# Macaron transformer block: mixture-of-experts feed-forwards around segment attention

A Trainium2 kernel in raw Bass, and a series of changes to it. Each change is traced through the code, then its result is given.

Each of the five engines gets its own instruction stream. `program` emits the same schedule on the four compute engines: a lead-in, a loop over `groups - 1`, and a closing part, while the sync engine moves the inputs and outputs. One pass of the loop runs two feed-forwards of 36 slots (nine experts of four column blocks) and one attention of 38 slots. Normalisation, routing and residual adds are cut into `PREP` and `FINISH` steps that run beside those slots through `beside`. Weights and activations are split into high and low float32r parts and multiplied by `split3`. Every order between engines comes from counting semaphores such as `hid_silu`, `down_done`, `side_made` and `side_used`, and buffers such as `h_hi`, `stats`, `rstd` and `x_hat` are reused.

## The inputs

The reference program's inputs, by name, type and shape:

~~~text
L0_attn_seq: float32 [8, 256, 128]
L0_attn_g_norm: float32 [128]
L0_attn_W_qkv: float32 [128, 3072]
L0_attn_W_out: float32 [1024, 128]
L0_attn_pm: float32 [2, 16, 16, 64]
L0_ffn_shared_w1: float32 [512, 128]
L0_ffn_shared_w2: float32 [128, 512]
L0_ffn_experts_w1: float32 [8, 512, 128]
L0_ffn_experts_w2: float32 [8, 128, 512]
L0_ffn_gate_w: float32 [8, 128]
~~~

## The kernel

This version passes the check below. Parts that the changes do not touch are left out, as marked.

~~~python
from contextlib import ExitStack
import concourse.bass as bass
from concourse import mybir
F32 = mybir.dt.float32
F32R = mybir.dt.float32r
BF16 = mybir.dt.bfloat16
ALU = mybir.AluOpType
ACT = mybir.ActivationFunctionType
AX_X = mybir.AxisListType.X
P = 128
N = 512
NT = N // P
HEADS, DH, SEG, PM = 16, 64, 64, 16
HP = HEADS // 2
PAIRS = HP * NT
KEYS = P + PM
OWN = (0, P + 2 * PM)
PERSISTENT = slice(P, P + 2 * PM)
EXPERTS = 8
FE = 1 + EXPERTS
FJ = 4
FC = FE * FJ
LN_EPS = 1e-5
RMS_EPS = 2.0 ** -23
MASKED = -1e30
QK_COLS = 3 * DH
Q_AT = 2 * FE
K_AT = Q_AT + HP * QK_COLS // N
V_AT = K_AT + HP * QK_COLS // N
OUT_AT = V_AT + 2
BLOCKS = OUT_AT + 2
STAGES = 8
LAG = 3
ACT_HI, POOL_HI = (0, 3), (1, 2)
GATES_AT = 2
SR = 4
HR = 3
PR = 3
LEAD = 6
UNITS = 4 * HP
TAIL = LAG + 1
HEAD = 4
T_LAG, AV_LAG = 2, 3
O_LAG = NT - 1 + AV_LAG
W_LAG = O_LAG + 3
ACT_NORMS = UNITS - LEAD
SLOTS = NT * (HP - 1) + W_LAG + 1
PREP = {"stats": 0, "variance": 1, "rstd": 1, "x_hat": 3, "x_hat_rest": 4, "transpose": 8, "split": 8,
        "logits": 12, "copy": 12, "compare": 13, "ties": 14, "rank": 15, "chosen": 15, "centre": 16,
        "tanh": 17, "gates": 17, "gates_t": 21, "gates_split": 21}
ROWS = range(PREP["logits"])
PREP_END = PREP["gates_split"] + 1
FINISH = {"transpose": 0, "add": 0}
def macaron(nc, x_in, weights, gate_w, g_norm, pm_k, pm_v, rotary, x_out):
    groups = x_in.shape[0] - 1
    ctx = ExitStack()
    with ctx:
        def sb(name, shape, dt=F32):
            return ctx.enter_context(nc.sbuf_tensor(name, shape, dt))
        def sem(name):
            return ctx.enter_context(nc.semaphore(name))
        w_hi = sb("w_hi", [P, BLOCKS * N], F32R)
        w_lo = sb("w_lo", [P, BLOCKS * N], F32R)
        values = sb("values", [P, NT, HEADS * DH])
        k_diag = [sb(f"k_diag{i}", [P, NT, 2 * KEYS]) for i in range(2)]
# ... lines 66 to 99 left out
        pmv_sb = sb("pmv_sb", [96, HP, P], F32R)
        stats = sb("stats", [P, NT, 6])
        mean_vars = [sb(f"mean_var{i}", [P, NT, 2]) for i in range(2)]
        rstd = sb("rstd", [P, 2, NT])
        minus_half = sb("minus_half", [P, NT])
        logits = sb("logits", [P, NT, EXPERTS])
        top8 = sb("top8", [P, NT, EXPERTS])
        cmp_ge, cmp_gt = (x_hat[:, i:i + NT // 2, :].rearrange("p a (b e j) -> p (a b) e j", e=EXPERTS, j=EXPERTS)
                          for i in (0, NT // 2))
        rank = sb("rank", [P, NT, EXPERTS])
        top_sum = sb("top_sum", [P, NT, 1])
        centred = sb("centred", [P, NT, EXPERTS])
        tanhs = sb("tanhs", [P, NT, EXPERTS])
        gates = sb("gates", [P, NT, EXPERTS])
        neg_max = sb("neg_max", [P, 4, 2])
        row_sum = sb("row_sum", [P, 4, 2])
        row_inv = sb("row_inv", [P, 4, 2])
        warm = sb("warm", [P, 1])
        bank = [ctx.enter_context(nc.psum_tensor(f"bank{i}", [P, N], F32)) for i in range(8)]
        side = bank[7]
        ld_x, ld_gate, ld_small, ld_pmv, st_out = sem("ld_x"), sem("ld_gate"), sem("ld_small"), sem("ld_pmv"), sem("st_out")
        ld_w = [sem(f"ld_w{i}") for i in range(STAGES)]
        split_hi, split_lo = sem("split_hi"), sem("split_lo")
        consts_pool, consts_act, consts_dve, pool_self = sem("consts_pool"), sem("consts_act"), sem("consts_dve"), sem("pool_self")
        hid_made, hid_silu, hid_hi_act, hid_hi_pool, hid_lo = (
            sem("hid_made"), sem("hid_silu"), sem("hid_hi_act"), sem("hid_hi_pool"), sem("hid_lo"))
        down_done, y_used, gcols_made, gcols_copied, acc_added = (
            sem("down_done"), sem("y_used"), sem("gcols_made"), sem("gcols_copied"), sem("acc_added"))
        side_made, side_used = sem("side_made"), sem("side_used")
        passed = sem("passed")
        stats_ready, rstd_ready, xhat_ready, norm_hi_ready = (
            sem("stats_ready"), sem("rstd_ready"), sem("xhat_ready"), sem("norm_hi_ready"))
        prep_self, norm_self, centred_ready, tanh_ready, gates_ready, gates_hi_ready = (
            sem("prep_self"), sem("norm_self"), sem("centred_ready"), sem("tanh_ready"), sem("gates_ready"), sem("gates_hi_ready"))
        v_made, v_copied, proj_made, rot_mul, q_ready, k_ready, k_added, rstd_self = (
            sem("v_made"), sem("v_copied"), sem("proj_made"), sem("rot_mul"), sem("q_ready"), sem("k_ready"),
# ... lines 136 to 139 left out
        t_made, t_copied, norm_done, av_done = (
            sem("t_made"), sem("t_copied"), sem("norm_done"), sem("av_done"))
        o_hi, o_lo, wout_done, yatt_copied = sem("o_hi"), sem("o_lo"), sem("wout_done"), sem("yatt_copied")
        def w1(part, e, j):
            return part[:, 2 * e * N + j * P:2 * e * N + (j + 1) * P]
        def w2(part, e, j):
            return part[:, (2 * e + 1) * N + j * P:(2 * e + 1) * N + (j + 1) * P]
        def y_bank(e, f, role):
            odd = f % 2 if isinstance(f, int) else 1 - role // 2
            return bank[4 + (e + odd) % 2][:]
        def wait(eng, s, value):
            if not isinstance(value, int) or value > 0:
                eng.wait_ge(s, value)
        def wait_apart(eng, *waits):
            for s, v in waits:
                wait(eng, s, v)
            eng.sem_inc(passed, 1)
        def program(eng, ffn_slot, ffn, attention, prep, finish, start):
            start()
            prep(ROWS, role=0, n=0, r=0, m=0, src=x1, loads=1)
            def beside_lead_in(slot):
                at = PREP["logits"] + 2 * slot
                prep(range(at, min(at + 2, PREP_END)), role=0, n=0, r=0, m=0, src=x1, loads=1)
            ffn(beside_lead_in, f=0, role=0, m=0, before=None, splits=True)
            for c in range(FC, FC + TAIL):
                ffn_slot(c, f=0, role=0)
            finish(None, role=0, m=3, count=0, g=0)
            prep(None, role=1, n=1, r=0, m=4, src=x2)
            def beside_first_attention(slot):
                prep(slot - 3, role=0, n=2, r=1, m=5, src=x1, loads=2)
            attention(a=0, m=4, beside=beside_first_attention, before=None, then=dict(f=1, role=0, m=5))
            with eng.Fori(0, groups - 1) as g:
                def beside_first_ffn(slot):
                    finish(slot - 4, role=1, m=10 * g + 8, count=g, g=g)
                    prep(slot - 7, role=2, n=3 * g + 3, r=2 * g + 2, m=10 * g + 9, src=x3)
                ffn(beside_first_ffn, f=2 * g + 1, role=0, m=10 * g + 5, before="attention", attentions=g + 1)
                def beside_second_ffn(slot):
                    finish(slot - 5, role=0, m=10 * g + 12, count=2 * g + 1, g=g)
                    prep(slot - 7, role=1, n=3 * g + 4, r=g + 1, m=10 * g + 13, src=x2)
                    prep(slot - 13, role=0, n=3 * g + 5, r=2 * g + 3, m=10 * g + 14, src=x1, loads=g + 3)
                ffn(beside_second_ffn, f=2 * g + 2, role=2, m=10 * g + 9, before=dict(f=2 * g + 1, role=0))
                def beside_attention(slot):
                    finish(slot - 4, role=2, m=10 * g + 17, count=2 * g + 2, g=g)
                attention(a=g + 1, m=10 * g + 13, beside=beside_attention, before=dict(f=2 * g + 2, role=2),
                          then=dict(f=2 * g + 3, role=0, m=10 * g + 14))
            g = groups - 1
            finish(None, role=1, m=10 * g + 8, count=g, g=g)
            prep(None, role=2, n=3 * g + 3, r=2 * g + 2, m=10 * g + 9, src=x3)
            ffn(None, f=2 * g + 1, role=2, m=10 * g + 9, before=None, unused=HEAD)
            for c in range(FC, FC + TAIL):
                ffn_slot(c, f=2 * g + 1, role=2, unused=HEAD)
            finish(None, role=2, m=10 * g + 12, count=2 * g + 1, g=g)
        def steps_of(slot, schedule):
            slots = range(PREP_END) if slot is None else slot if isinstance(slot, range) else [slot]
            return [step for step, at in schedule.items() if at in slots]
        block = ctx.enter_context(nc.Block())
        @block.sync
        def _(sp):
            sp.sem_inc(st_out, 16)
            sp.dma_start(x1[:], x_in[0]).then_inc(ld_x, 16)
            sp.dma_start(gate_raw[:], gate_w).then_inc(ld_gate, 16)
            for b, blk in enumerate(split_order()):
                slot = b % (STAGES - 2)
                if b == blocks_before(1):
                    sp.dma_start(x_hat_stage(values), pm_v).then_inc(ld_pmv, 16)
                    for dst, src in ((g_col[:], g_norm), (pmk_sb[:], pm_k), (tables[:], rotary)):
                        sp.dma_start(dst, src).then_inc(ld_small, 16)
                if b >= STAGES - 2:
                    sp.wait_ge(split_lo, b - (STAGES - 2) + 1)
                sp.dma_start(stage(values, slot), weights[:, blk * N:(blk + 1) * N]).then_inc(ld_w[slot], 16)
            sp.wait_ge(side_used, 4)
            sp.dma_start(x1[:], x_in[1]).then_inc(ld_x, 16)
            with sp.Fori(0, groups - 1) as g:
                wait_apart(sp, (side_used, 10 * g + 13))
                sp.dma_start(x1[:], x_in[2:][g]).then_inc(ld_x, 16)
                wait_apart(sp, (side_used, 10 * g + 18))
                sp.dma_start(x_out[g], x3[:]).then_inc(st_out, 16)
# ... lines 217 to 221 left out
        def _(pe):
            def split3(out, lhs_hi, lhs_lo, rhs_hi, rhs_lo, start, stop):
                nc.tensor.matmul(out, lhs_hi, rhs_hi, start=start, stop=False)
                nc.tensor.matmul(out, lhs_hi, rhs_lo, start=False, stop=False)
                return nc.tensor.matmul(out, lhs_lo, rhs_hi, start=False, stop=stop)
            def start():
                pe.wait_ge(consts_pool, 1)
            def first_product(c, f, role, m, unused=0):
                if c == 0:
                    pe.wait_ge(side_used, m + 1)
                e, j = divmod(c, FJ)
                wait(pe, hid_silu, FC * f + unused + c - 3)
                split3(bank[c % 4][:], w1(w_hi, e, j), w1(w_lo, e, j), norm_hi[role][:],
                       norm_lo[role][:], True, True).then_inc(hid_made, 1)
            def spread_gates(e, f, role, m, attentions):
                if e == 1:
                    pe.wait_ge(side_used, m + 3)
                    if attentions is not None:
                        pe.wait_ge(yatt_copied, attentions)
                wait(pe, gcols_copied, EXPERTS * f + e - 1)
                nc.tensor.matmul(bank[6][:], pick[:, e - 1:e].broadcast_to([DH, P]),
                                 gates_t[role // 2][:], start=True, stop=True).then_inc(gcols_made, 1)
            def ffn_slot(c, f, role, m=None, begun=0, attentions=None, unused=0, splits=False):
                if splits and c < FC and c % FJ == 0:
                    pe.wait_ge(split_lo, blocks_before(c // FJ + 1))
                if FJ <= c < FC and c % FJ == GATES_AT:
                    spread_gates(c // FJ, f, role, m, attentions)
                if begun <= c < FC:
                    first_product(c, f, role, m, unused)
                if LAG <= c < FC + LAG:
                    d = c - LAG
                    e, j = divmod(d, FJ)
                    if j == 0:
                        wait(pe, y_used, FE * f + e - 1)
                    pe.wait_ge(hid_lo, FC * f + d + 1)
                    split3(y_bank(e, f, role), w2(w_hi, e, j), w2(w_lo, e, j), h_hi[:, d % HR, :],
                           h_lo[:, d % HR, :], j == 0, j == FJ - 1).then_inc(down_done, 1)
            def ffn(beside, f, role, m, before, attentions=None, unused=0, splits=False):
                for c in range(FC):
                    ffn_slot(c, f, role, m, HEAD if before == "attention" else 0, attentions, unused, splits)
                    if isinstance(before, dict) and c < TAIL:
                        ffn_slot(FC + c, **before)
                    if beside:
                        beside(c)
            def attention(a, m, beside, before, then):
                xh, xl = norm_hi[1], norm_lo[1]
                pe.wait_ge(side_used, m + 1)
# ... lines 269 to 280 left out
                def project(w):
# ... lines 282 to 285 left out
                    parts = [x[:, at:at + P] for x in (w_hi, w_lo)]
                    split3(bank[w % 2][:], *parts, xh[:], xl[:], True, True).then_inc(proj_made, 1)
                def scores(s):
                    hp, p = divmod(s, NT)
# ... lines 290 to 322 left out
                def times_w_out(hp):
                    pe.wait_ge(o_lo, HP * a + hp + 1)
                    cols = slice(OUT_AT * N + hp * P, OUT_AT * N + (hp + 1) * P)
                    split3(bank[6][:], w_hi[:, cols], w_lo[:, cols], h_hi[:, hp % 2, :], h_lo[:, hp % 2, :],
                           hp == 0, hp == HP - 1).then_inc(wout_done, 1)
                if before:
                    pe.wait_ge(hid_silu, FC * (before["f"] + 1))
# ... lines 330 to 335 left out
                for s in range(SLOTS):
# ... lines 337 to 348 left out
                    beside(s)
            def prep(slot, role, n, r, m, src, loads=None):
                for step in steps_of(slot, PREP):
                    if step == "transpose":
                        pe.wait_ge(xhat_ready, n + 1)
                        wait(pe, side_used, m)
                        for t in range(NT):
                            last = nc.tensor.transpose(side[:, t * P:(t + 1) * P], x_hat[:, t, :], ident[:])
                        last.then_inc(side_made, 1)
                    if step == "logits" and role != 1:
                        pe.wait_ge(side_used, m + 1)
                        if isinstance(n, int):
                            pe.wait_ge(consts_dve, 1)
                        for t in range(NT):
                            rows = slice(t * P, (t + 1) * P)
                            last = split3(side[:, t * EXPERTS:(t + 1) * EXPERTS], norm_hi[role][:, rows],
                                          norm_lo[role][:, rows], gate_hi[:], gate_lo[:], True, True)
                        last.then_inc(side_made, 1)
                    if step == "gates_t" and role != 1:
                        pe.wait_ge(gates_ready, r + 1)
                        pe.wait_ge(side_used, m + 2)
                        for t in range(NT):
                            last = nc.tensor.transpose(side[0:EXPERTS, t * P:(t + 1) * P], gates[:, t, :], ident[:])
                        last.then_inc(side_made, 1)
            def finish(slot, role, m, count, g):
                for step in steps_of(slot, FINISH):
                    if step == "transpose":
                        if role == 1:
                            pe.wait_ge(yatt_copied, count + 1)
                        else:
                            pe.wait_ge(acc_added, EXPERTS * (count + 1))
                        pe.wait_ge(side_used, m)
                        for t in range(NT):
                            last = nc.tensor.transpose(side[:, t * P:(t + 1) * P], acc[:, t * P:(t + 1) * P], ident[:])
                        last.then_inc(side_made, 1)
            program(nc.tensor, ffn_slot, ffn, attention, prep, finish, start)
        @block.scalar
        def _(act):
            def split_block(b, blk):
                slot = b % (STAGES - 2)
                act.wait_ge(ld_w[slot], 16 * (b // (STAGES - 2) + 1))
                nc.scalar.activation(w_hi[:, blk * N:(blk + 1) * N], stage(values, slot), ACT.Copy).then_inc(split_hi, 1)
            order = split_order()
            def start():
                for b in range(blocks_before(1)):
                    split_block(b, order[b])
                act.wait_ge(ld_gate, 16)
                nc.scalar.activation(gate_hi[:], gate_raw[:], ACT.Copy).then_inc(consts_act, 1)
                act.wait_ge(consts_pool, 2)
                nc.scalar.activation(pick[:], pick_raw[:], ACT.Copy)
                act.wait_ge(ld_pmv, 16)
                nc.scalar.activation(pmv_sb[:], x_hat_stage(values), ACT.Copy).then_inc(consts_act, 1)
                act.wait_ge(ld_small, 16 * 3)
            def silu(c, f, role, unused=0):
                act.wait_ge(hid_made, FC * f + unused + c + 1)
                wait(act, hid_lo, FC * f + c - SR + 1)
                nc.scalar.activation(hidden[:, c % SR, :], bank[c % 4][:], ACT.Silu).then_inc(hid_silu, 1)
            def ffn_slot(c, f, role, begun=0, unused=0):
                if begun <= c < FC:
                    silu(c, f, role, unused)
                d = c - 1
                if 0 <= d < FC and d % FJ in ACT_HI:
                    act.wait_ge(hid_silu, FC * f + unused + d + 1)
                    wait(act, down_done, FC * f + d - HR + 1)
                    nc.scalar.activation(h_hi[:, d % HR, :], hidden[:, d % SR, :], ACT.Copy).then_inc(hid_hi_act, 1)
                if FJ <= c < FC and c % FJ == GATES_AT:
                    e = c // FJ
                    act.wait_ge(gcols_made, EXPERTS * f + e)
                    wait(act, y_used, FE * f + e - 1)
                    nc.scalar.activation(gate_cols[e % 2], bank[6][:], ACT.Copy).then_inc(gcols_copied, 1)
            def ffn(beside, f, role, m, before, attentions=None, unused=0, splits=False):
                for c in range(FC):
                    if splits and c % FJ == 0:
                        for b in range(blocks_before(c // FJ + 1), blocks_before(c // FJ + 2)):
                            split_block(b, order[b])
                    ffn_slot(c, f, role, HEAD if before == "attention" else 0, unused)
                    if isinstance(before, dict) and c < TAIL:
                        ffn_slot(FC + c, **before)
                    if beside:
                        beside(c)
                if role == 2 or splits:
                    nc.scalar.activation(warm[:], minus_half[:, 0:1], ACT.Exp)
            def attention(a, m, beside, before, then):
                for v in range(2 * NT):
                    if before and v < TAIL:
# ... lines 434 to 446 left out
                def copy_transposed(s):
# ... lines 448 to 451 left out
                    nc.scalar.activation(pm_t[hp % 2][:, p * P:(p + 1) * P], bank[4][0:6 * PM, 2 * P:3 * P], ACT.Copy)
                    nc.scalar.activation(probs_t[:, s % 2, :], bank[4][:, 0:2 * P], ACT.Copy).then_inc(t_copied, 1)
                def copy_output(hp):
                    act.wait_ge(av_done, PAIRS * a + NT * (hp + 1))
                    if hp >= 1:
                        act.wait_ge(o_lo, HP * a + hp)
                    nc.scalar.activation(acc[:], bank[5][:], ACT.Copy).then_inc(o_raw, 1)
                def normalise_second(s):
                    act.wait_ge(inv_ready, PAIRS * a + s + 1)
                    part = probs[s % PR][:, KEYS:2 * KEYS]
                    nc.scalar.activation(part, part, ACT.Copy, scale=row_inv[:, s % 4, 1:2]).then_inc(norm_done_act, 1)
                for s in range(SLOTS):
# ... lines 464 to 475 left out
                    beside(s)
                act.wait_ge(wout_done, HP * (a + 1))
                nc.scalar.activation(acc[:], bank[6][:], ACT.Copy).then_inc(yatt_copied, 1)
            def prep(slot, role, n, r, m, src, loads=None):
                for step in steps_of(slot, PREP):
                    if step == "split":
                        act.wait_ge(side_made, m + 1)
                        scale = g_col[:, 0:1] if role == 1 else 1.0
                        nc.scalar.activation(norm_hi[role][:], side[:], ACT.Copy, scale=scale).then_inc(norm_hi_ready, 1)
                    if step == "tanh" and role != 1:
                        act.wait_ge(centred_ready, r + 1)
                        nc.scalar.activation(tanhs[:], centred[:], ACT.Tanh).then_inc(tanh_ready, 1)
                    if step == "gates_split" and role != 1:
                        act.wait_ge(side_made, m + 3)
                        nc.scalar.activation(gates_t[role // 2][0:EXPERTS, :], side[0:EXPERTS, :],
                                             ACT.Copy).then_inc(gates_hi_ready, 1)
            def finish(slot, role, m, count, g):
                pass
            program(nc.scalar, ffn_slot, ffn, attention, prep, finish, start)
        @block.vector
        def _(dve):
# ... lines 497 to 503 left out
            def start():
                for i in range(2):
                    nc.vector.memset(gates_t[i][:].bitcast(F32), 0.0)
                    nc.vector.memset(k_diag[i][:], 0.0)
# ... lines 508 to 516 left out
            def use_output(e, f, role):
                dve.wait_ge(down_done, FC * f + FJ * (e + 1))
                y = y_bank(e, f, role)
                if e == 0:
                    nc.vector.tensor_scalar(acc[:], y, 0.5, None, ALU.mult).then_inc(y_used, 1)
                else:
                    dve.wait_ge(gcols_copied, EXPERTS * f + e)
# ... lines 524 to 526 left out
            def ffn_slot(c, f, role, unused=0):
                if c < FC:
                    dve.wait_ge(hid_silu, FC * f + unused + c + 1)
                    halves = FC // 2 * f + FJ // 2 * (c // FJ)
                    if c % FJ in ACT_HI:
                        dve.wait_ge(hid_hi_act, halves + ACT_HI.index(c % FJ) + 1)
                    else:
                        dve.wait_ge(hid_hi_pool, halves + POOL_HI.index(c % FJ) + 1)
                    wait(dve, down_done, FC * f + c - HR + 1)
                    nc.vector.tensor_tensor(h_lo[:, c % HR, :], hidden[:, c % SR, :],
                                            h_hi[:, c % HR, :].bitcast(F32), ALU.subtract).then_inc(hid_lo, 1)
                if FJ - 1 + LAG <= c < FC + LAG and (c - LAG) % FJ == FJ - 1:
                    use_output((c - LAG) // FJ, f, role)
            def ffn(beside, f, role, m, before, attentions=None, unused=0, splits=False):
                if splits:
                    for b in range(blocks_before(1)):
                        split_block(b, order[b])
                    split_small()
                for c in range(FC):
                    if splits and c % FJ == 0:
                        for b in range(blocks_before(c // FJ + 1), blocks_before(c // FJ + 2)):
                            split_block(b, order[b])
                    ffn_slot(c, f, role, unused)
                    if isinstance(before, dict) and c < TAIL:
                        ffn_slot(FC + c, **before)
                    if beside:
                        beside(c)
            def attention(a, m, beside, before, then):
                def rotate(w):
                    hp, j = divmod(w, 4)
                    dve.wait_ge(proj_made, UNITS * a + w + 1)
                    if j == 0:
                        wait(dve, q_ready, HP * a + hp)
                    if j == 2:
                        wait(dve, k_ready, HP * a + hp)
                    table = tables[:, j:j + 1, :].broadcast_to([P, 2, N // 2])
                    nc.vector.tensor_tensor(hidden[:, j, :].rearrange("p (b n) -> p b n", b=2),
                                            bank[w % 2][:].rearrange("p (b n) -> p b n", b=2), table,
                                            ALU.mult).then_inc(rot_mul, 1)
                def find_max(s):
                    dve.wait_ge(s_made, PAIRS * a + s + 1)
                    nc.vector.tensor_reduce(neg_max[:, s % 4, :], bank[2 + s % 2][:, 0:2 * KEYS].rearrange(
                        "p (h k) -> p h k", h=2), AX_X, ALU.max, negate=True).then_inc(max_ready, 1)
                def invert_sums(s):
                    dve.wait_ge(exp_done, 2 * (PAIRS * a + s + 1))
                    nc.vector.reciprocal(row_inv[:, s % 4, :], row_sum[:, s % 4, :]).then_inc(inv_ready, 1)
                def normalise(s):
                    dve.wait_ge(inv_ready, PAIRS * a + s + 1)
                    for h in range(1 if s < ACT_NORMS else 2):
                        part = probs[s % PR][:, h * KEYS:(h + 1) * KEYS]
                        last = nc.vector.tensor_scalar(part, part, row_inv[:, s % 4, h:h + 1], None, ALU.mult)
                    last.then_inc(norm_done, 1)
                def persistent_parts(s):
                    return (probs[s % PR][:, PERSISTENT],
                            pm_parts[:, s % 2, :].rearrange("p (i k) -> p i k", i=3))
                def persistent_hi(s):
                    raw, parts = persistent_parts(s)
                    dve.wait_ge(norm_done, PAIRS * a + s + 1)
                    dve.wait_ge(norm_done_act, ACT_NORMS * a + min(s + 1, ACT_NORMS))
                    if s >= 2:
                        dve.wait_ge(t_made, PAIRS * a + s - 1)
                    nc.vector.tensor_copy(parts[:, 0:3:2, :], raw.unsqueeze(1).broadcast_to([P, 2, 2 * PM])).then_inc(parts_hi, 1)
                def persistent_lo(s):
                    raw, parts = persistent_parts(s)
                    dve.wait_ge(parts_hi, PAIRS * a + s + 1)
                    nc.vector.tensor_tensor(parts[:, 1, :], raw, parts[:, 0, :].bitcast(F32), ALU.subtract).then_inc(p_ready, 1)
                def output_low(hp):
                    dve.wait_ge(o_hi, HP * a + hp + 1)
                    nc.vector.tensor_tensor(h_lo[:, hp % 2, :], acc[:], h_hi[:, hp % 2, :].bitcast(F32),
                                            ALU.subtract).then_inc(o_lo, 1)
                for w in range(LEAD):
                    rotate(w)
                    if before and w < TAIL:
                        ffn_slot(FC + w, **before)
                for s in range(SLOTS):
                    if s < PAIRS:
                        find_max(s)
                    if 0 <= s - 1 < PAIRS:
                        normalise(s - 1)
                    if s + LEAD < UNITS:
                        rotate(s + LEAD)
                    if 0 <= s - 1 < PAIRS:
                        persistent_hi(s - 1)
                    if s < PAIRS:
                        invert_sums(s)
                    if 0 <= s - 1 < PAIRS:
                        persistent_lo(s - 1)
                    if s > O_LAG and (s - O_LAG - 1) % NT == 0 and (s - O_LAG - 1) // NT < HP:
                        output_low((s - O_LAG - 1) // NT)
                    beside(s)
            LINKS = 5
            def prep(slot, role, n, r, m, src, loads=None):
                for step in steps_of(slot, PREP):
                    if step == "stats":
                        if role == 0:
                            dve.wait_ge(ld_x, 16 * loads)
                        else:
                            dve.wait_ge(side_used, m)
                        for t in range(NT):
                            last = nc.vector.bn_stats(stats[:, t, :], src[:, t, :])
                        last.then_inc(norm_self, 1)
                    if step == "variance":
                        wait_apart(dve, (norm_self, n + 1))
                        for t in range(NT):
                            last = nc.vector.bn_aggr(mean_vars[role % 2][:, t, :], stats[:, t, :])
                        last.then_inc(stats_ready, 1)
                    if step in ("x_hat", "x_hat_rest"):
                        if step == "x_hat":
                            dve.wait_ge(rstd_ready, n + 1)
                        for t in range(NT // 2) if step == "x_hat" else range(NT // 2, NT):
                            last = nc.vector.tensor_scalar(x_hat[:, t, :], src[:, t, :], mean_vars[role % 2][:, t, 0:1],
                                                           rstd[:, 1, t:t + 1], ALU.subtract, ALU.mult)
                        if step == "x_hat_rest":
                            last.then_inc(xhat_ready, 1)
                    if step == "split":
                        dve.wait_ge(norm_hi_ready, n + 1)
                        high = norm_hi[role][:].bitcast(F32)
                        if role == 1:
                            nc.vector.scalar_tensor_tensor(norm_lo[role][:], side[:], g_col[:, 0:1], high,
                                                           ALU.mult, ALU.subtract).then_inc(side_used, 1)
                        else:
                            nc.vector.tensor_tensor(norm_lo[role][:], side[:], high, ALU.subtract).then_inc(side_used, 1)
                    if role == 1:
                        continue
                    def link(ins, done):
                        ins.then_inc(prep_self, 1)
                        dve.wait_ge(prep_self, LINKS * r + done)
# ... lines 654 to 676 left out
                    if step == "centre":
                        nc.vector.scalar_tensor_tensor(centred[:], top_sum[:].broadcast_to([P, NT, EXPERTS]), -0.5,
                                                       logits[:], ALU.mult, ALU.add).then_inc(centred_ready, 1)
                    if step == "gates":
                        dve.wait_ge(tanh_ready, r + 1)
# ... lines 682 to 688 left out
            def finish(slot, role, m, count, g):
                for step in steps_of(slot, FINISH):
                    if step == "add":
                        dve.wait_ge(side_made, m + 1)
                        old, new = ((x1, x2), (x2, x3), (x3, x3))[role]
                        if role == 1:
                            wait(dve, st_out, 16 * g + 16)
                        nc.vector.tensor_tensor(new[:], side[:].rearrange("p (t d) -> p t d", t=NT), old[:],
                                                ALU.add).then_inc(side_used, 1)
            program(nc.vector, ffn_slot, ffn, attention, prep, finish, start)
        @block.gpsimd
        def _(pool):
            done = [0]
            def link(ins):
                done[0] += 1
                ins.then_inc(pool_self, 1)
                pool.wait_ge(pool_self, done[0])
            def start():
                nc.gpsimd.memset(minus_half[:], -0.5)
                link(nc.gpsimd.memset(ident[:], 0.0))
                nc.gpsimd.affine_select(out=ident[:], in_=ident[:], compare_op=ALU.not_equal, fill=1.0, base=0,
                                        pattern=[[-1, P]], channel_multiplier=1).then_inc(consts_pool, 1)
                link(nc.gpsimd.memset(pick_raw[:], 0.0))
                link(nc.gpsimd.affine_select(out=pick_raw[:], in_=pick_raw[:], compare_op=ALU.not_equal, fill=1.0,
                                             base=0, pattern=[[-1, EXPERTS]], channel_multiplier=1))
                nc.gpsimd.affine_select(out=pick_raw[:], in_=pick_raw[:], compare_op=ALU.not_equal, fill=1.0,
                                        base=-32, pattern=[[-1, EXPERTS]], channel_multiplier=1).then_inc(consts_pool, 1)
                pool.wait_ge(consts_pool, 2)
            def later_constants():
                nc.gpsimd.memset(below[:], 1.0)
                link(nc.gpsimd.memset(above[:], 1.0))
                for x, sign in ((below, 1), (above, -1)):
                    nc.gpsimd.affine_select(out=x[:], in_=x[:], compare_op=ALU.is_gt, fill=0.0, base=0,
                                            pattern=[[sign, EXPERTS], [-sign, EXPERTS]], channel_multiplier=0)
                nc.gpsimd.memset(ident_bf[:], 0.0)
                link(nc.gpsimd.memset(mask_bf[:], 0.0))
                link(nc.gpsimd.affine_select(out=ident_bf[:], in_=ident_bf[:], compare_op=ALU.not_equal, fill=1.0,
                                             base=0, pattern=[[-1, P]], channel_multiplier=1))
                for at in OWN:
                    own = mask_bf[:, at:at + P]
                    link(nc.gpsimd.affine_select(out=own, in_=own, compare_op=ALU.is_ge, fill=MASKED, base=0,
                                                 pattern=[[-1, P]], channel_multiplier=1))
                    link(nc.gpsimd.memset(mask_bf[SEG:P, at:at + SEG], MASKED))
                for quarter, (first, second) in enumerate(((1.0, 0.0), (0.0, 1.0), (1.0, 0.0), (0.0, 1.0))):
                    rows = slice(quarter * 32, (quarter + 1) * 32)
                    link(nc.gpsimd.memset(head_rows[rows, 0:1], first))
                    link(nc.gpsimd.memset(head_rows[rows, 1:2], second))
                pool.sem_inc(consts_pool, 1)
                pool.wait_ge(ld_small, 16 * 3)
            def add_output(e, f):
                pool.wait_ge(y_used, FE * f + e + 1)
                if e >= 2:
                    pool.wait_ge(acc_added, EXPERTS * f + e - 1)
                nc.gpsimd.tensor_tensor(acc[:], acc[:], gated[e % 2], ALU.add).then_inc(acc_added, 1)
            def ffn_slot(c, f, role, unused=0):
                if c < FC and c % FJ in POOL_HI:
                    wait_apart(pool, (hid_silu, FC * f + unused + c + 1), (down_done, FC * f + c - HR + 1))
                    nc.gpsimd.tensor_scalar(h_hi[:, c % HR, :], hidden[:, c % SR, :], 1.0, 1.0,
                                            ALU.mult, ALU.mult).then_inc(hid_hi_pool, 1)
                d = c - LAG - 1
                if d >= 2 * FJ - 1 and d % FJ == FJ - 1:
                    add_output(d // FJ, f)
            def ffn(beside, f, role, m, before, attentions=None, unused=0, splits=False):
                if splits:
                    later_constants()
                if before == "attention":
                    pool.wait_ge(wout_done, HP * attentions)
                for c in range(FC):
                    ffn_slot(c, f, role, unused)
                    if isinstance(before, dict) and c < TAIL:
                        ffn_slot(FC + c, **before)
                    if beside:
                        beside(c)
            def attention(a, m, beside, before, then):
                def add_products(w):
                    hp, j = divmod(w, 4)
                    if j == 1:
                        pool.wait_ge(rot_mul, UNITS * a + w + 1)
                        if hp >= 2:
                            pool.wait_ge(s_made, PAIRS * a + NT * (hp - 1))
                        nc.gpsimd.tensor_tensor(q_rot[hp % 2], hidden[:, 0, :], hidden[:, 1, :],
                                                ALU.add).then_inc(q_ready, 1)
                    if j == 3:
                        pool.wait_ge(rot_mul, UNITS * a + w + 1)
                        if hp >= 2:
                            pool.wait_ge(s_made, PAIRS * a + NT * (hp - 1))
                        nc.gpsimd.tensor_tensor(hidden[:, 2, :], hidden[:, 2, :], hidden[:, 3, :],
                                                ALU.add).then_inc(k_added, 1)
                        wait_apart(pool, (k_added, HP * a + hp + 1))
                        for h in range(2):
                            nc.gpsimd.tensor_scalar(k_diag[hp % 2][:, :, OWN[h]:OWN[h] + P],
# ... lines 780 to 784 left out
                def output_hi(hp):
                    waits = [(o_raw, HP * a + hp + 1)]
                    if hp >= 2:
                        waits.append((wout_done, HP * a + hp - 1))
                    wait_apart(pool, *waits)
                    nc.gpsimd.tensor_scalar(h_hi[:, hp % 2, :], acc[:], 1.0, 1.0, ALU.mult, ALU.mult).then_inc(o_hi, 1)
                if before:
                    for c in range(FC, FC + TAIL):
                        ffn_slot(c, **before)
                for w in range(LEAD):
                    add_products(w)
                for s in range(SLOTS):
                    if s >= O_LAG and (s - O_LAG) % NT == 0 and (s - O_LAG) // NT < HP:
                        output_hi((s - O_LAG) // NT)
                    if s + LEAD < UNITS:
                        add_products(s + LEAD)
                    beside(s)
            def prep(slot, role, n, r, m, src, loads=None):
                for step in steps_of(slot, PREP):
                    if step == "rstd":
                        wait_apart(pool, (stats_ready, n + 1))
                        factor, term = (1 + RMS_EPS, LN_EPS * RMS_EPS) if role == 1 else (1.0, LN_EPS)
                        nc.gpsimd.tensor_scalar(rstd[:, 0, :], mean_vars[role % 2][:, :, 1], factor, term,
                                                ALU.mult, ALU.add).then_inc(rstd_self, 1)
                        wait_apart(pool, (rstd_self, n + 1))
                        nc.gpsimd.tensor_tensor(rstd[:, 1, :], rstd[:, 0, :], minus_half[:], ALU.pow).then_inc(rstd_ready, 1)
            def finish(slot, role, m, count, g):
                pass
            program(nc.gpsimd, ffn_slot, ffn, attention, prep, finish, start)
def stage(values, slot):
    return values[:, slot // 2, slot % 2 * N:(slot % 2 + 1) * N]
def x_hat_stage(values):
    return values[0:96, NT - 1, :].rearrange("p (h d) -> p h d", h=HP)
def blocks_before(experts):
    rest = BLOCKS - Q_AT
    experts = min(experts, FE)
    return 2 * experts + (rest * (experts - 1) + FE - 2) // (FE - 1)
def split_order():
    order = []
    for e in range(FE):
        order += [2 * e, 2 * e + 1]
        while len(order) < blocks_before(e + 1):
            order.append(Q_AT + len(order) - 2 * (e + 1))
    return order
def kernel(L0_attn_seq, L0_attn_g_norm, L0_attn_W_qkv, L0_attn_W_out, L0_attn_pm,
           L0_ffn_shared_w1, L0_ffn_shared_w2, L0_ffn_experts_w1, L0_ffn_experts_w2, L0_ffn_gate_w):
    import numpy as np
    import concourse.bacc as bacc
    from concourse import mybir as mb
    from concourse.bass_utils import run_bass_kernel_spmd
    seq, wqkv, wout, pm = (np.asarray(a) for a in (L0_attn_seq, L0_attn_W_qkv, L0_attn_W_out, L0_attn_pm))
    b, s, d = seq.shape
    groups = b * s // N
# ... lines 838 to 868 left out
    for name, a in ins.items():
        arrays[name] = np.ascontiguousarray(a)
        args.append(nc.dram_tensor(name, a.shape, mb.dt.from_np(a.dtype), kind="ExternalInput").ap())
    args.append(nc.dram_tensor("out", shape, mb.dt.float32, kind="ExternalOutput").ap())
# ... lines 873 to 877 left out
~~~

## The check

Each version is built for the chip and then run in the instruction-level simulator with its race detector on. The run must end, and the outputs must be finite and agree with the reference within bounds. A version can fail by a data race (a PSUM bank conflict among them), a semaphore race, a deadlock, NaN or inf, wrong values, a read of memory that it has not written, or a refusal by the build. The simulator fills memory that was never written with NaN and refuses most reads of bytes that still belong to an earlier tile.

## Change 1, to the kernel above

~~~diff
--- before.py
+++ after.py
@@ -117,6 +117,7 @@
         warm = sb("warm", [P, 1])
         bank = [ctx.enter_context(nc.psum_tensor(f"bank{i}", [P, N], F32)) for i in range(8)]
         side = bank[7]
+        v_bank = (bank[2], bank[3], bank[6])
         ld_x, ld_gate, ld_small, ld_pmv, st_out = sem("ld_x"), sem("ld_gate"), sem("ld_small"), sem("ld_pmv"), sem("st_out")
         ld_w = [sem(f"ld_w{i}") for i in range(STAGES)]
         split_hi, split_lo = sem("split_hi"), sem("split_lo")
@@ -156,10 +157,12 @@
             eng.sem_inc(passed, 1)
         def program(eng, ffn_slot, ffn, attention, prep, finish, start):
             start()
+            def routing(slot):
+                at = PREP["logits"] + 2 * slot
+                return range(at, at + 2) if slot < 4 else range(PREP["gates_t"], PREP_END) if slot == 5 else range(0)
             prep(ROWS, role=0, n=0, r=0, m=0, src=x1, loads=1)
             def beside_lead_in(slot):
-                at = PREP["logits"] + 2 * slot
-                prep(range(at, min(at + 2, PREP_END)), role=0, n=0, r=0, m=0, src=x1, loads=1)
+                prep(routing(slot), role=0, n=0, r=0, m=0, src=x1, loads=1)
             ffn(beside_lead_in, f=0, role=0, m=0, before=None, splits=True)
             for c in range(FC, FC + TAIL):
                 ffn_slot(c, f=0, role=0)
@@ -176,7 +179,7 @@
                 def beside_second_ffn(slot):
                     finish(slot - 5, role=0, m=10 * g + 12, count=2 * g + 1, g=g)
                     prep(slot - 7, role=1, n=3 * g + 4, r=g + 1, m=10 * g + 13, src=x2)
-                    prep(slot - 13, role=0, n=3 * g + 5, r=2 * g + 3, m=10 * g + 14, src=x1, loads=g + 3)
+                    prep(slot - 11, role=0, n=3 * g + 5, r=2 * g + 3, m=10 * g + 14, src=x1, loads=g + 3)
                 ffn(beside_second_ffn, f=2 * g + 2, role=2, m=10 * g + 9, before=dict(f=2 * g + 1, role=0))
                 def beside_attention(slot):
                     finish(slot - 4, role=2, m=10 * g + 17, count=2 * g + 2, g=g)
~~~

The change adds the name `v_bank`, spreads the lead-in's routing steps through a new function `routing`, and starts the role 0 `prep` in `beside_second_ffn` two slots earlier. Two things are to be checked: whether `routing` runs every remaining step before `spread_gates` needs `gates_t`, and whether the role 1 transposes have read `x_hat` before the role 0 `x_hat` step overwrites it.

`routing` gives slots 0 to 2 the steps 12 to 17, slot 3 the empty steps 18 and 19, slot 4 nothing and slot 5 `range(21, 22)`, which holds `gates_t` and `gates_split`. `spread_gates` first runs in `ffn_slot(6)`, behind `beside(5)`, and waits for `side_used` 3. Every lead-in step is issued before it, and `v_bank` only names banks.

In `beside_second_ffn` the role 1 prep has offset 7: `x_hat` in slots 10 and 11, `transpose` and `split` in slot 15. The role 0 prep now has offset 11, so its `x_hat` step falls in slot 14. There DVE waits only for `rstd_ready` 3g + 6, which comes from GpSimd and says nothing of the transposes. DVE's first wait that covers them is `hid_hi_act` in `ffn_slot(15)`, one slot later.

The other waits in slot 14 reach `down_done` FC·f + 12 and `hid_silu` FC·f + 15, both fed by PE's slot 14, ahead of the transposes. DVE therefore overwrites `x_hat` rows 0 and 1 with values from `x1` while PE still has role 1's rows to read: a data race.

Verdict: it fails with a data race.

Result: the version failed with a data race.

~~~text
RaceCondition: Single-core race (core 0)
WRITE(x_hat) without proper synchronization with prior op READ(x_hat) which is PE instruction #991, but this WRITE is only synchronized with PE instructions through #984.
Prior Instruction I-1773 :  PE Matmult wait:S[side_used]>=R[PE_tmp_1770] out=[dt.float32@bank7_set:[[512, 128], [1, 128]]] in=[dt.float32@ident_set:[[128, 128], [1, 128]], dt.float32@x_hat_set:[[512, 128], [1, 128]]] start_tensor_calc=True stop_tensor_calc=True is_transpose=True tile_size=(128, 128) tile_position=(0, 0) 
[cut]
~~~

## Change 2, to the kernel above

~~~diff
--- before.py
+++ after.py
@@ -45,9 +45,10 @@
 W_LAG = O_LAG + 3
 ACT_NORMS = UNITS - LEAD
 SLOTS = NT * (HP - 1) + W_LAG + 1
-PREP = {"stats": 0, "variance": 1, "rstd": 1, "x_hat": 3, "x_hat_rest": 4, "transpose": 8, "split": 8,
-        "logits": 12, "copy": 12, "compare": 13, "ties": 14, "rank": 15, "chosen": 15, "centre": 16,
-        "tanh": 17, "gates": 17, "gates_t": 21, "gates_split": 21}
+PREP = {"stats": 0, "variance": 1, "rstd": 5, "x_hat": 6, "x_hat_rest": 7, "transpose": 10, "split": 10,
+        "logits": 14, "copy": 14, "compare": 15, "ties": 16, "rank": 16, "chosen": 17, "centre": 17,
+        "tanh": 18, "gates": 18, "gates_t": 22, "gates_split": 22}
+LATE = 34
 ROWS = range(PREP["logits"])
 PREP_END = PREP["gates_split"] + 1
 FINISH = {"transpose": 0, "add": 0}
@@ -117,6 +118,7 @@
         warm = sb("warm", [P, 1])
         bank = [ctx.enter_context(nc.psum_tensor(f"bank{i}", [P, N], F32)) for i in range(8)]
         side = bank[7]
+        v_bank = (bank[2], bank[3], bank[6])
         ld_x, ld_gate, ld_small, ld_pmv, st_out = sem("ld_x"), sem("ld_gate"), sem("ld_small"), sem("ld_pmv"), sem("st_out")
         ld_w = [sem(f"ld_w{i}") for i in range(STAGES)]
         split_hi, split_lo = sem("split_hi"), sem("split_lo")
@@ -156,10 +158,12 @@
             eng.sem_inc(passed, 1)
         def program(eng, ffn_slot, ffn, attention, prep, finish, start):
             start()
+            def routing(slot):
+                at = PREP["logits"] + 2 * slot
+                return range(at, at + 2) if slot < 3 else range(PREP["gates_t"], PREP_END) if slot == 5 else range(0)
             prep(ROWS, role=0, n=0, r=0, m=0, src=x1, loads=1)
             def beside_lead_in(slot):
-                at = PREP["logits"] + 2 * slot
-                prep(range(at, min(at + 2, PREP_END)), role=0, n=0, r=0, m=0, src=x1, loads=1)
+                prep(routing(slot), role=0, n=0, r=0, m=0, src=x1, loads=1)
             ffn(beside_lead_in, f=0, role=0, m=0, before=None, splits=True)
             for c in range(FC, FC + TAIL):
                 ffn_slot(c, f=0, role=0)
~~~

The change moves most `PREP` steps to later slots, adds `LATE` and `v_bank`, and spreads the lead-in's routing steps through a new function `routing`. Two things are to be checked: whether the overlapping role 1 and role 0 preps in `beside_second_ffn` keep their uses of `stats`, `rstd` and `x_hat` apart, and whether every `PREP` step falls in a slot that each caller of `prep` reaches.

In `beside_second_ffn` role 1 has offset 7 and role 0 offset 13. Role 1's `variance` reads `stats` in slot 8; role 0 rewrites it in slot 13, behind role 1's `x_hat`, whose `rstd_ready` wait rests on GpSimd having seen that `stats_ready`. Role 1 reads `rstd` in slots 13 and 14; GpSimd rewrites it in slot 18, after `ffn_slot(18)` has waited for `down_done` FC·f + 16. PE issues that product in slot 18, behind its slot 17 wait for role 1's `xhat_ready`. Role 0 writes `x_hat` in slot 19, behind the role 1 `split` of slot 17, which waits on ACT and so on the last transpose; matmuls complete in program order (the Trainium skill, TensorE: Matmul & The Clock Gate). All three buffers stay apart.

The last step is 22. `ROWS` covers 0 to 13, `routing` covers 14 to 19 in slots 0 to 2 and 22 in slot 5, before `spread_gates` at slot 6; 20 and 21 hold no step. Elsewhere step 22 falls in slot 25 of 38, 29 of 36, and 22 + 13 = 35, the last of the 36. `prep(None, …)` takes `range(23)`. Every step is reached.

Verdict: it passes the check.

Result: the version passed the check.

## Change 3, to the kernel above

~~~diff
--- before.py
+++ after.py
@@ -601,13 +601,15 @@
                 for s in range(SLOTS):
                     if s < PAIRS:
                         find_max(s)
+                    if ACT_NORMS <= s - 1 < PAIRS:
+                        invert_sums(s - 1)
                     if 0 <= s - 1 < PAIRS:
                         normalise(s - 1)
                     if s + LEAD < UNITS:
                         rotate(s + LEAD)
                     if 0 <= s - 1 < PAIRS:
                         persistent_hi(s - 1)
-                    if s < PAIRS:
+                    if s < ACT_NORMS:
                         invert_sums(s)
                     if 0 <= s - 1 < PAIRS:
                         persistent_lo(s - 1)
@@ -819,6 +821,9 @@
     rest = BLOCKS - Q_AT
     experts = min(experts, FE)
     return 2 * experts + (rest * (experts - 1) + FE - 2) // (FE - 1)
+def split_at(c):
+    b = blocks_before((c + 1) // FJ + 1) + (c + 1) % FJ
+    return b if b < blocks_before((c + 1) // FJ + 2) else None
 def split_order():
     order = []
     for e in range(FE):
~~~

The change moves `invert_sums` for pairs from `ACT_NORMS` on into the next slot, just before their `normalise`, and adds a function `split_at`. Two things are to be checked: whether each pair is inverted exactly once and in order, so that `inv_ready` matches what `normalise` and `normalise_second` await, and whether `row_sum` still holds a pair's sums when its later `invert_sums` reads them.

`ACT_NORMS` is 26 and `PAIRS` 32. The condition `s < ACT_NORMS` inverts pairs 0 to 25 in their own slots; `ACT_NORMS <= s - 1 < PAIRS` inverts 26 to 31 in slots 27 to 32, all below `SLOTS` = 38. That is 32 rising increments of `inv_ready`. `normalise(s)` waits for the count s + 1, and for pair 26 onward that increment is the instruction just ahead of it. From pair 26 `normalise` takes both heads; ACT's share, 26 increments of `norm_done_act`, needs only pairs 0 to 25. Counts and waits agree.

`row_sum` has four slots, so pair 26 shares slot 2 with pair 30 and pair 27 shares slot 3 with pair 31. The exponentials of pair 30 need its maximum, which `find_max(30)` supplies in slot 30; `normalise(26)` has awaited the end of `invert_sums(26)` in slot 27. Pair 27 stands likewise, slot 28 against 31. Pairs 28 to 31 meet new sums only in the next attention, and ACT first passes `wout_done`, which follows `output_low(7)` of DVE slot 35. Each pair's sums are intact when read; `split_at` is a definition without a call.

Verdict: it passes the check.

Result: the version passed the check.

## Change 4, on top of change 2

~~~diff
--- before.py
+++ after.py
@@ -47,7 +47,7 @@
 SLOTS = NT * (HP - 1) + W_LAG + 1
 PREP = {"stats": 0, "variance": 1, "rstd": 5, "x_hat": 6, "x_hat_rest": 7, "transpose": 10, "split": 10,
         "logits": 14, "copy": 14, "compare": 15, "ties": 16, "rank": 16, "chosen": 17, "centre": 17,
-        "tanh": 18, "gates": 18, "gates_t": 22, "gates_split": 22}
+        "tanh": 20, "gates": 20, "gates_t": 24, "gates_split": 24}
 LATE = 34
 ROWS = range(PREP["logits"])
 PREP_END = PREP["gates_split"] + 1
@@ -160,7 +160,7 @@
             start()
             def routing(slot):
                 at = PREP["logits"] + 2 * slot
-                return range(at, at + 2) if slot < 3 else range(PREP["gates_t"], PREP_END) if slot == 5 else range(0)
+                return range(at, at + 2) if slot < 4 else range(PREP["gates_t"], PREP_END) if slot == 5 else range(0)
             prep(ROWS, role=0, n=0, r=0, m=0, src=x1, loads=1)
             def beside_lead_in(slot):
                 prep(routing(slot), role=0, n=0, r=0, m=0, src=x1, loads=1)
~~~

The change moves the `tanh` and `gates` steps and the `gates_t` and `gates_split` steps two slots later in `PREP`, and lets `routing` cover one more lead-in slot. Two things are to be checked: whether `routing` runs every lead-in step before `spread_gates` waits on `side_used`, and whether the role 0 `prep` in `beside_second_ffn` reaches its last step within the `FC` slots.

`routing` now gives slots 0 to 3 the steps 14 to 21, so `tanh` and `gates` at 20 run beside slot 3. Slot 5 takes `range(24, 25)`, which is `gates_t` and `gates_split`. `spread_gates` at slot 6 waits for `side_used` 3, and all three lead-in uses of `side` have been issued by then.

In `beside_second_ffn` the role 0 prep runs as `prep(slot - 13, …)`, and `slot` ends at `FC` - 1 = 35, so the highest step is 22. `gates_t` and `gates_split` at 24 would need slot 37. They are never issued there.

For `g` = 0 the count of `side_used` entering that prep is 14; its `split` and `copy` make it 16, and the third use is missing on every engine. In the following attention `finish` for role 2 has `m` = 17. PE waits there for `side_used` 17, with 16 reached. DVE, in its `add`, waits for `side_made` 18, with 16 made. PE cannot make `side_made` until DVE uses a buffer, and DVE cannot use one until PE makes two: the circle is closed, a deadlock.

Verdict: it deadlocks.

Result: the version deadlocked.

~~~text
DeadlockException: Deadlock detected!
simulate(): machine quiescent with 16 timeline(s) still parked — deadlock:
  Core 0: DVE waits for PE, PE waits for DVE.
  The program has branches, so an instruction said to be still to come may never run.
  Core 0: DVE is stuck at I-6816 (TensorTensor, kernel.py:700): side_made (Sem129) is 16 and must be >= 18. PE I-1159 (Matmult, kernel.py:386) adds 1 on each pass of its loop, and PE is stuck in that loop at I-2218; 13 more instructions would add to it.
  Core 0: PE is stuck at I-2218 (Matmult, kernel.py:386): side_used (Sem130) is 16 and must be >= 17. DVE I-5952 (TensorTensor, kernel.py:700) adds 1 on each pass of its loop, a
~~~

## Change 5, to the kernel above

~~~diff
--- before.py
+++ after.py
@@ -622,6 +622,7 @@
                             dve.wait_ge(ld_x, 16 * loads)
                         else:
                             dve.wait_ge(side_used, m)
+                        wait(dve, stats_ready, n)
                         for t in range(NT):
                             last = nc.vector.bn_stats(stats[:, t, :], src[:, t, :])
                         last.then_inc(norm_self, 1)
@@ -802,7 +803,7 @@
             def prep(slot, role, n, r, m, src, loads=None):
                 for step in steps_of(slot, PREP):
                     if step == "rstd":
-                        wait_apart(pool, (stats_ready, n + 1))
+                        wait_apart(pool, (stats_ready, n + 1), (xhat_ready, n))
                         factor, term = (1 + RMS_EPS, LN_EPS * RMS_EPS) if role == 1 else (1.0, LN_EPS)
                         nc.gpsimd.tensor_scalar(rstd[:, 0, :], mean_vars[role % 2][:, :, 1], factor, term,
                                                 ALU.mult, ALU.add).then_inc(rstd_self, 1)
@@ -819,6 +820,9 @@
     rest = BLOCKS - Q_AT
     experts = min(experts, FE)
     return 2 * experts + (rest * (experts - 1) + FE - 2) // (FE - 1)
+def split_at(c):
+    b = blocks_before((c + 1) // FJ + 1) + (c + 1) % FJ
+    return b if b < blocks_before((c + 1) // FJ + 2) else None
 def split_order():
     order = []
     for e in range(FE):
~~~

The change makes the `stats` step wait on `stats_ready` and the `rstd` step also wait on `xhat_ready`, both for the preceding prep, and adds a function `split_at`. Two things are to be checked: whether the vector engine issues the preceding prep's `variance` step before it waits on `stats_ready`, and whether `xhat_ready` can reach `n` without any GpSimd instruction behind the new wait.

`stats_ready` rises once per prep, in `variance`, and the preps are numbered 0, 1 and 2, then 3g + 3, 3g + 4 and 3g + 5 in the loop. For `n` = 0 the helper `wait` emits nothing. Only two preps overlap: in `beside_second_ffn` role 1 has `variance` in slot 1 + 7 = 8, and role 0 reaches `stats` in slot 13 asking for 3g + 5, the count which that `variance` gives. Elsewhere the preceding prep is fully issued. DVE always waits for an instruction already ahead of it.

On GpSimd the role 0 `rstd` comes in slot 14 and asks for `xhat_ready` 3g + 5, added by role 1's `x_hat_rest` in DVE slot 11. To get there DVE needs `rstd_ready` 3g + 5, from GpSimd slot 8, and `hid_hi_pool` from GpSimd slots up to 10. All of these precede the new wait. The old wait for `stats_ready` 3g + 6 already depends on DVE slot 14, so no progress is lost; the same order holds for the preps that run one after another. `split_at` adds no instruction.

Verdict: it passes the check.

Result: the version passed the check.

## Change 6, on top of change 3

~~~diff
--- before.py
+++ after.py
@@ -624,6 +624,7 @@
                             dve.wait_ge(ld_x, 16 * loads)
                         else:
                             dve.wait_ge(side_used, m)
+                        wait(dve, stats_ready, n)
                         for t in range(NT):
                             last = nc.vector.bn_stats(stats[:, t, :], src[:, t, :])
                         last.then_inc(norm_self, 1)
@@ -821,9 +822,6 @@
     rest = BLOCKS - Q_AT
     experts = min(experts, FE)
     return 2 * experts + (rest * (experts - 1) + FE - 2) // (FE - 1)
-def split_at(c):
-    b = blocks_before((c + 1) // FJ + 1) + (c + 1) % FJ
-    return b if b < blocks_before((c + 1) // FJ + 2) else None
 def split_order():
     order = []
     for e in range(FE):
~~~

The change makes the `stats` step on the vector engine wait until `stats_ready` reaches `n` before it writes `stats`, and removes the function `split_at`. Two things are to be checked: whether nothing in the kernel still calls `split_at`, and whether `n` in every call of `prep`, the interleaved ones in `beside_second_ffn` included, equals the number of `variance` steps issued earlier on that engine.

`split_at` exists in the version it starts from only as a definition. The kernel without that function builds, so none of its lines call the name, and the lines that added the definition hold no call either. Block splitting goes through `split_order`, `blocks_before` and `split_block`. Removing the definition changes no instruction.

`variance` adds one to `stats_ready` per prep. On DVE the lead-in prep has `n` = 0 and `wait` skips a zero. The role 1 prep with `n` = 1 follows one `variance`, and the prep beside the first attention, `n` = 2, follows two. In pass g the first feed-forward starts `stats` in slot 7 with `n` = 3g + 3, after three lead-in counts and three per earlier pass. In `beside_second_ffn` role 1 starts in slot 7 with 3g + 4 and issues `variance` in slot 8, making 3g + 5. Role 0 reaches `stats` in slot 13 and waits for exactly 3g + 5. The closing prep, g = `groups - 1`, waits for 3g + 3 after `groups - 1` full passes. Each count is supplied by an instruction already ahead on the queue, so the wait is always met.

Verdict: it passes the check.

Result: the version passed the check.
